# A change to a kernel

A Trainium2 kernel in raw Bass. Each change is traced through the code before it is run; then its result is given, and at the end why.

## The inputs

From the reference program:

~~~python
kernel_name = 'mk_xattn_ffn_d2_seqx_r4_5eabf1'
~~~

The reference program's inputs, by name, type and shape:

~~~text
x: float32 [16, 256, 256]
ctx_1024: float32 [16, 256, 256]
mask_1x1xSxS2_if1: int32 [1, 1, 256, 256]
L0_xattn_Wq: float32 [256, 256]
L0_xattn_bq: float32 [256]
L0_xattn_Wk: float32 [256, 256]
L0_xattn_bk: float32 [256]
L0_xattn_Wv: float32 [256, 256]
L0_xattn_bv: float32 [256]
L0_xattn_Wo: float32 [256, 256]
L0_xattn_bo: float32 [256]
L0_ffn_router_w: float32 [256, 16]
L0_ffn_router_b: float32 [16]
L0_ffn_gate_up_proj: float32 [16, 256, 512]
L0_ffn_gate_up_bias: float32 [16, 512]
L0_ffn_down_proj: float32 [16, 256, 256]
L0_ffn_down_bias: float32 [16, 256]
L1_xattn_Wq: float32 [256, 256]
L1_xattn_bq: float32 [256]
L1_xattn_Wk: float32 [256, 256]
L1_xattn_bk: float32 [256]
L1_xattn_Wv: float32 [256, 256]
L1_xattn_bv: float32 [256]
L1_xattn_Wo: float32 [256, 256]
L1_xattn_bo: float32 [256]
L1_ffn_w_gate: int32 [768, 256]
L1_ffn_w_up: int32 [768, 256]
L1_ffn_w_down: int32 [256, 768]
~~~

## The kernel

This version passes the check below. Parts that the changes do not touch are left out, as marked.

~~~python
from contextlib import ExitStack
import numpy as np
import concourse.bass as bass
from concourse import mybir
ALU = mybir.AluOpType
ACT = mybir.ActivationFunctionType
F32 = mybir.dt.float32
F32R = mybir.dt.float32r
F16 = mybir.dt.float16
BF16 = mybir.dt.bfloat16
I32 = mybir.dt.int32
U32 = mybir.dt.uint32
AX_X = mybir.AxisListType.X
P = 128
D = 256
KC = D // P
TOKENS = 4096
H = 16
E = 16
DH = D // H
UNIT = 256
UNITS = TOKENS // UNIT
QT = UNIT // P
# ... lines 24 to 36 left out
def attention(nc, tag, x_in, x_out, ctx_t, w, masks, query_rows, key_rows):
    with ExitStack() as ctx:
        def sb(name, shape, dt=F32):
            return ctx.enter_context(nc.sbuf_tensor(f"{tag}_{name}", shape, dt))
# ... lines 41 to 48 left out
        ps_s = ctx.enter_context(nc.psum_tensor(f"{tag}_ps_s", [P, 2, QT, UNIT], F32))
        ps_t = ctx.enter_context(nc.psum_tensor(f"{tag}_ps_t", [P, 2, QT, UNIT], F32))
        ps_o = ctx.enter_context(nc.psum_tensor(f"{tag}_ps_o", [P, 2, 2, UNIT], F32))
        ps_a = ctx.enter_context(nc.psum_tensor(f"{tag}_ps_a", [P, 2, UNIT], F32))
# ... lines 53 to 57 left out
        wo = sb("wo", [P, 2, 4, D], F32R)
# ... lines 59 to 64 left out
        if masks:
            mraw = sb("mraw", [P, 2, QT, UNIT], I32)
            mbias = sb("mbias", [P, 2, QT, UNIT], BF16)
        half = sb("half", [P, QT])
        xin = sb("xin", [P, 2, QT, D])
        xbo = sb("xbo", [P, 2, QT, D])
# ... lines 71 to 75 left out
        v1 = sb("v1", [P, 2, QT, H, 32])
        stats = sb("stats", [P, QT, 6])
        mv = sb("mv", [P, QT, 2])
        rstd = sb("rstd", [P, QT])
        xn = sb("xn", [P, QT, D])
# ... lines 81 to 83 left out
        mx = sb("mx", [P, QT, H])
        mt = sb("mt", [H, 2, UNIT], F16)
        pt = sb("pt", [P, 8, QT, span])
        rec = sb("rec", [P, UNIT])
        recs = sb("recs", [P, UNIT])
        an = sb("an", [P, 2, UNIT])
        ahi = sb("ahi", [P, 4, UNIT], F32R)
        alo = sb("alo", [P, 4, UNIT], F32R)
        yout = sb("yout", [P, 2, QT, D])
# ... lines 93 to 102 left out
        weights = [(w[name], dst, w_raw[:, 2 * n:2 * n + (4 if name == "wo" else 2)], scale if name == "wq" else 1.0)
                   for n, (name, dst) in enumerate((("wq", wq), ("wk", wk), ("wv", wv), ("wo", wo)))]
        def load_unit(sp, u, b):
            for q, view in enumerate(x_in(u)):
                sp.dma_start(xin[:, b, q], view).then_inc(x_loaded[b], 16)
            sp.dma_start(cin[:, b], ctx_t(u)).then_inc(ctx_loaded[b], 16)
        with nc.Block() as block:
            @block.sync
            def _(sp):
                for n, (src, dst, raw, by) in enumerate(weights):
# ... lines 113 to 127 left out
            def _(act):
                for n, (src, dst, raw, by) in enumerate(weights):
# ... lines 130 to 142 left out
            def _(dve):
                nc.vector.memset(ks[:], 0.0).then_inc(ks_set, 1)
                for n, (src, dst, raw, by) in enumerate(weights):
# ... lines 146 to 152 left out
        c1 = CREDIT
        stats_done = sem("stats_done"); mv_done = sem("mv_done"); rs1 = sem("rs1"); rstd_done = sem("rstd_done")
        xn_done = sem("xn_done"); xt_done = sem("xt_done"); xhi_done = sem("xhi_done"); xlo_done = sem("xlo_done")
        chi_done = sem("chi_done"); clo_done = sem("clo_done"); xbo_done = sem("xbo_done")
# ... lines 157 to 160 left out
        ml_done = sem("ml_done"); m_stacked = sem("m_stacked")
        st_done = sem("st_done"); exp_done = sem("exp_done"); pv_done = sem("pv_done")
        rec_done = sem("rec_done"); recs_done = sem("recs_done"); an_done = sem("an_done")
        ahi_done = sem("ahi_done"); alo_done = sem("alo_done"); alo3_done = sem("alo3_done"); wo_done = sem("wo_done"); y_done = sem("y_done")
        stored = [sem("stored0"), sem("stored1")]
        counters = {
            "act": [xhi_done, qh_done, kh_done, mh_done, exp_done, ahi_done],
            "dve": [stats_done, mv_done, xlo_done, ql_done, kl_done, v1_done, max_done, ml_done,
                    rec_done, recs_done, an_done, alo3_done, y_done],
# ... lines 170 to 183 stand in the diff
        with nc.Block() as block:
            @block.sync
            def _(sp):
                def load(u, b):
                    sp.wait_ge(xn_done, c1 + 2 * (u - 1))
                    sp.wait_ge(xbo_done, c1 + u - 1)
                    sp.sem_inc(apart, 1)
# ... lines 191 to 197 stand in the diff
                            sp.sem_inc(apart, 1)
                        for n in (0, 2, 1):
                            sp.wait_ge(ql_done if n == 1 else qh_done, c1 + u + 3)
                            sp.dma_start(qs[32 * n:32 * n + 32, b].rearrange("d (j m) t -> d j (m t)", m=2),
                                         nat[:, n % 2].rearrange("p m t -> p (m t)")).then_inc(qs_stacked, 16)
                        for n in (0, 1, 2):
# ... lines 204 to 208 left out
                                             ).then_inc(ks_stacked, 16)
                    if s:
                        for i, done in ((0, mh_done), (1, ml_done)):
                            sp.wait_ge(done, c1 + u + 2)
                            row = rows_s + 2 * i
                            sp.dma_start(qs[row:row + 2, 1 - b], mt[:, i, :]).then_inc(m_stacked, 16)
# ... lines 215 to 241 stand in the diff
                    if not p:
                        for g in range(3 if t else 0):
                            part_low(g)
                        return
                    n = u + 2
# ... lines 247 to 249 left out
                    nc.gpsimd.tensor_scalar(rstd[:], mv[:, :, 1], EPS, None, ALU.add).then_inc(rs1, 1)
# ... lines 251 to 255 left out
                    for q in range(QT):
# ... lines 257 to 267 left out
                    pool.wait_ge(y_done, c1 + n - 1)
                    for q in range(QT):
                        last = nc.gpsimd.tensor_tensor(xbo[:, b, q], xin[:, b, q], bo[:], ALU.add)
                    last.then_inc(xbo_done, 1)
                run_units(pool, step)
# ... lines 273 to 279 stand in the diff
                        nc.scalar.activation(pt[:, h % 8], ps_t[:, h % 2, :, 0:span], ACT.Exp).then_inc(exp_done, 1)
                    def part_high(g):
                        act.wait_ge(an_done, c1 + 4 * u + g + 1)
                        act.wait_ge(wo_done, c1 + u)
                        nc.scalar.copy(ahi[:, g], an[:, g % 2]).then_inc(ahi_done, 1)
                    def project_high(part, done, ps, bias, high_done):
# ... lines 286 to 289 left out
                        for m in range(2):
                            last = nc.scalar.activation(nat[:, part, m], ps[:, m], ACT.Identity, bias=bias[:, m:m + 1])
                        last.then_inc(high_done, 1)
                    for step_h in range(H + LAG):
                        if t and step_h < H:
                            exps(step_h)
                        if p and step_h == 8:
                            act.wait_ge(xt_done, c1 + u + 3)
                            act.wait_ge(q_done, c1 + u + 2)
                            nc.scalar.copy(xhi[:], ps_a[:]).then_inc(xhi_done, 1)
                        if p and step_h == 12:
# ... lines 301 to 329 stand in the diff
                            dve.wait_ge(alo_done, c1 + 3 * u)
                            dve.wait_ge(alo3_done, c1 + u)
                        else:
                            dve.wait_ge(alo_done, c1 + 3 * u + g - 1)
                        nc.vector.tensor_tensor(an[:, g % 2], ps_o[:, g % 2, g // 2], recs[:], ALU.mult).then_inc(an_done, 1)
                    def project_low(part, hi_done, ps, bias, stacked, lo_done):
# ... lines 336 to 338 left out
                        for m in range(2):
                            last = nc.vector.scalar_tensor_tensor(nat[:, part, m], ps[:, m], bias[:, m:m + 1],
                                                                  nat[:, part - 1, m], ALU.add, ALU.subtract)
                        last.then_inc(lo_done, 1)
                    for step_h in range(H + LAG):
                        h = step_h - LAG
# ... lines 345 to 349 left out
                        if p and step_h == 1:
                            dve.wait_ge(x_loaded[b], (n - b) * 16 + 32)
                            for q in range(QT):
                                nc.vector.bn_stats(stats[:, q], xin[:, b, q]).then_inc(stats_done, 1)
                            for q in range(QT):
# ... lines 355 to 358 left out
                        if p and step_h == 10:
                            dve.wait_ge(xhi_done, c1 + n + 1)
                            dve.wait_ge(q_done, c1 + n)
                            nc.vector.tensor_tensor(xlo[:], ps_a[:], xhi[:].bitcast(F32), ALU.subtract).then_inc(xlo_done, 1)
                        if p and step_h == 13:
# ... lines 364 to 371 stand in the diff
                            dve.wait_ge(m_stacked, 32 * (u + 1))
# ... lines 373 to 379 stand in the diff
                        dve.wait_ge(v_done, c1 + n + 1)
                        if t:
                            dve.wait_ge(pv_done, c1 + 4 * u + 4)
                        for q in range(QT):
                            last = nc.vector.tensor_tensor(v1[:, b, q, :, 0:DH],
# ... lines 385 to 399 stand in the diff
                start(pe, counters["pe"])
                def three(out, pairs):
                    ops = [(x, y) for ah, al, bh, bl in pairs for x, y in ((ah, bh), (ah, bl), (al, bh))]
# ... lines 403 to 409 stand in the diff
                        pe.wait_ge(an_done, c1 + 4 * u + g - 1)
                        for kt in range(QT):
                            for j in range(4):
                                h = 4 * g + j
                                out = ps_o[32 * j:32 * j + 32, g % 2, g // 2]
# ... lines 415 to 417 left out
                                else:
                                    last = nc.tensor.matmul(out, v1[:, b, kt, h], pt[:, h % 8, kt],
                                                            start=kt == 0, stop=kt == QT - 1, tile_position=(0, 32 * j))
                        last.then_inc(pv_done, 1)
                    for step_h in range(H + LAG):
                        if t and step_h < H:
                            h = step_h
# ... lines 425 to 428 left out
                            for k in range(QT):
                                if masks:
                                    nc.tensor.matmul(ps_t[:, h % 2, k], ident16[:], mbias[:, 1, k], start=True, stop=False)
                                seen = slice(k * P, k * P + P) if kinds else slice(0, UNIT)
# ... lines 433 to 439 left out
                        if s and step_h >= LAG:
                            h = step_h - LAG
# ... lines 442 to 445 left out
                            pe.wait_ge(max_done, c1 + 16 * (u + 1) + h - 1)
                            for q in range(QT):
                                if masks:
                                    nc.tensor.matmul(ps_s[:, h % 2, q], ident16[:], mbias[:, 0, q], start=True, stop=False)
                                seen = slice(q * P, q * P + P) if kinds else slice(0, UNIT)
# ... lines 451 to 456 stand in the diff
                            pe.wait_ge(xn_done, c1 + 2 * n + 2)
                            pe.wait_ge(y_done, c1 + u)
                            pe.wait_ge(ml_done, c1 + u + 1)
                            for q in range(QT):
                                for c in range(KC):
                                    last = nc.tensor.transpose(ps_a[:, c, q * P:q * P + P], xn[:, q, c * P:c * P + P], ident[:])
                            last.then_inc(xt_done, 1)
                        if p and step_h == 11:
                            pe.wait_ge(xlo_done, c1 + n + 1)
                            for m in range(2):
                                cols = slice(m * P, m * P + P)
                                last = three(ps_a[:, m], [(wq[:, 0, c, cols], wq[:, 1, c, cols], xhi[:, c], xlo[:, c]) for c in range(KC)])
                            last.then_inc(q_done, 1)
                        if p and step_h == 13:
                            pe.wait_ge(clo_done, c1 + n + 1)
                            pe.wait_ge(v1_done, c1 + n)
                            for m in range(2):
                                cols = slice(m * P, m * P + P)
                                last = three(ps_b[:, m], [(wk[:, 0, c, cols], wk[:, 1, c, cols], chi[:, b, c], clo[:, b, c]) for c in range(KC)])
                            last.then_inc(k_done, 1)
                    if s:
                        pe.wait_ge(max_done, c1 + 16 * (u + 1) + 16)
                        pe.wait_ge(ql_done, c1 + n + 1 if p else c1 + n)
                        pe.wait_ge(y_done, c1 + u)
                        for q in range(QT):
                            last = nc.tensor.transpose(ps_a[0:H, 0, q * P:q * P + P], mx[:, q, :], ident[:])
                        last.then_inc(mtr_done, 1)
                    if p:
                        pe.wait_ge(kl_done, c1 + n + 1)
                        for q in range(QT):
# ... lines 487 to 503 stand in the diff
    T = TOKENS // P
    C = 4
    CH = T // C
    K = 4
    R = SLOT_ROWS
# ... lines 509 to 512 left out
    with ExitStack() as ctx:
        def sb(name, shape, dt=F32):
            return ctx.enter_context(nc.sbuf_tensor(f"ex_{name}", shape, dt))
        def sem(name):
            return ctx.enter_context(nc.semaphore(f"ex_{name}"))
# ... lines 518 to 527 left out
        with ExitStack() as rctx:
            def rt(name, shape, dt=F32):
                return rctx.enter_context(nc.sbuf_tensor(f"rt_{name}", shape, dt))
            def rsem(name):
                return rctx.enter_context(nc.semaphore(f"rt_{name}"))
# ... lines 533 to 554 left out
            def chunks(eng, step):
                with eng.Fori(0, CH // 2 - 1) as r:
# ... lines 557 to 560 left out
            with nc.Block() as block:
# ... lines 562 to 576 left out
                    def step(u, r, b, more):
                        if more:
                            sp.wait_ge(xn_done, u * C + C)
                            load(u + 2, b)
                        for n in range(2 if more or b == 0 else 0):
                            sp.wait_ge(w_lo, u * 4 + 2 * n + 2)
                            sp.sem_inc(apart, 1)
                            load_weights(u * 2 + n + 2, n)
                        sp.wait_ge(hi_done, u + 1)
                        sp.sem_inc(apart, 1)
                        sp.wait_ge(lo_done, CREDIT + u + 1)
                        sp.sem_inc(apart, 1)
                        sp.dma_start(rows_dram[bass.ds(u * C * P, C * P), :].rearrange("(q p) d -> p q d", p=P),
                                     xh[:, b].rearrange("p q a d -> p q (a d)")).then_inc(h_stored[b], 16)
# ... lines 591 to 594 left out
                def _(pool):
# ... lines 596 to 611 left out
                    def step(u, r, b, more):
                        pool.wait_ge(mv_done, u * C + C)
                        pool.sem_inc(apart, 1)
                        nc.gpsimd.tensor_scalar(rstd[:], mv[:, :, 1], EPS, None, ALU.add).then_inc(var_done, 1)
                        pool.wait_ge(var_done, u + 1)
                        nc.gpsimd.tensor_tensor(rstd[:], rstd[:], half[:], ALU.pow).then_inc(rstd_done, 1)
                        pool.wait_ge(hi_done, u + 1)
                        nc.gpsimd.tensor_tensor(xh[:, b, :, 1], xn[:, b], xh[:, b, :, 0], ALU.subtract).then_inc(lo_done, 1)
# ... lines 620 to 622 left out
                def _(dve):
# ... lines 624 to 627 left out
                    nc.vector.tensor_scalar(g_bias[:, :, 2:4], g_bias[:, :, 2:4], WS, None, ALU.add)
                    dve.sem_inc(lg_added, CREDIT)
                    def choose(u, b):
                        dve.wait_ge(lg_done, CREDIT + u + 1)
                        nc.vector.tensor_tensor(logits[:], ps_l[:, b, 0:C * E].rearrange("p (q e) -> p q e", e=E),
                                                rb[:].unsqueeze(1).to_broadcast([P, C, E]), ALU.add).then_inc(lg_added, 1)
# ... lines 634 to 669 left out
                    with dve.Fori(1, CH // 2) as r:
# ... lines 671 to 675 left out
                    def step(u, r, b, more):
                        for n in range(2):
                            e = u * 2 + n
                            act.wait_ge(w_loaded[n], u * 32 + 32)
                            nc.scalar.activation(gu_hi[:, bass.ds(e, 1)].rearrange("p o c n -> p (o c) n"), raw[:, n, 0:KC], ACT.Copy, scale=WS).then_inc(w_hi, 1)
                            nc.scalar.activation(dn_hi[:, bass.ds(e, 1)].rearrange("p o c n -> p (o c) n"), raw[:, n, KC].rearrange("p (c n) -> p c n", c=KC), ACT.Copy, scale=WS).then_inc(w_hi, 1)
                        act.wait_ge(xn_done, u * C + C)
                        act.wait_ge(h_stored[b], r * 16 + 16)
                        nc.scalar.copy(xh[:, b, :, 0], xn[:, b]).then_inc(hi_done, 1)
                        act.wait_ge(xt_done, CREDIT + u + 1)
                        nc.scalar.copy(xt[:], ps_x[:]).then_inc(xt_copied, 1)
# ... lines 687 to 693 left out
                    def step(u, r, b, more):
                        pe.wait_ge(xn_done, u * C + C)
                        for q in range(C):
                            for c in range(KC):
                                last = nc.tensor.transpose(ps_x[:, c, q * P:q * P + P], xn[:, b, q, c * P:c * P + P], ident[:])
                        last.then_inc(xt_done, 1)
                        pe.wait_ge(xt_copied, u + 1)
                        pe.wait_ge(lg_added, CREDIT + u - 1)
                        for q in range(C):
                            for c in range(KC):
                                last = nc.tensor.matmul(ps_l[:, b, q * E:q * E + E], xt[:, c, q * P:q * P + P], rw[:, c], start=c == 0, stop=c == KC - 1)
                        last.then_inc(lg_done, 1)
# ... lines 706 to 720 left out
            with nc.Block() as block:
                @block.vector
                def _(dve):
# ... lines 724 to 736 left out
                    then(nc.vector.reciprocal(total[:], total[:]))
# ... lines 738 to 743 left out
                    then(nc.vector.tensor_tensor_scan(upto[:].rearrange("p e t -> p (e t)"), carry[:].rearrange("p e t -> p (e t)"),
                                                      prod[:, 0:T // K].rearrange("p a k e -> p (a k e)"), 0.0, ALU.mult, ALU.add))
# ... lines 746 to 748 left out
                    then(nc.vector.tensor_tensor_scan(end[:], one_e[:], tiles[:], 0.0, ALU.mult, ALU.add))
# ... lines 750 to 752 left out
                    then(nc.vector.tensor_tensor(rank[:], rank[:], ps_r[:, 1].rearrange("p (t e) -> p t e", e=E), ALU.add))
                    then(nc.vector.tensor_tensor(rank[:], rank[:], first[:].unsqueeze(1).to_broadcast([P, T, E]), ALU.add))
# ... lines 755 to 776 left out
                    then(nc.vector.tensor_scalar(tokenf[:], ps_t[:, 0:NH], float(TOKENS // 2), None, ALU.add))
# ... lines 778 to 804 left out
        with ExitStack() as cctx:
            def cb(name, shape, dt=F32):
                return cctx.enter_context(nc.sbuf_tensor(f"cp_{name}", shape, dt))
            def csem(name):
                return cctx.enter_context(nc.semaphore(f"cp_{name}"))
# ... lines 810 to 817 left out
            yout = cb("yout", [P, 2, 2, D])
            idx_set = csem("idx_set"); xt_done = csem("xt_done"); xt_copied = csem("xt_copied"); gu_done = csem("gu_done")
            gate_done = csem("gate_done"); up_done = csem("up_done"); upg_done = csem("upg_done"); sg_done = csem("sg_done")
            act_done = csem("act_done"); ahi_done = csem("ahi_done"); alo_done = csem("alo_done")
            y_done = csem("y_done"); y_copied = csem("y_copied")
            gathered = [csem("gathered0"), csem("gathered1")]; stored = [csem("stored0"), csem("stored1")]
            def run(eng, counts, step):
                for s in counts:
                    eng.sem_inc(s, CREDIT)
                for i in range(-3, 2):
                    step(i, i % 2)
                with eng.Fori(1, TILES // 2 - 2) as r:
# ... lines 830 to 833 left out
            def live(i, ahead):
                return not isinstance(i, int) or 0 <= i + ahead < TILES
# ... lines 836 to 845 left out
            with nc.Block() as block:
                @block.sync
                def _(sp):
                    def step(i, b):
                        if live(i, -2):
                            sp.wait_ge(y_copied, at(i - 2))
                            sp.sem_inc(apart, 1)
                            sp.dma_start(y_dram[bass.ds((i - 2) * R, R), :].rearrange("(q p) d -> p q d", p=P), yout[:, b]).then_inc(stored[b], 16)
                    for s in stored:
                        sp.sem_inc(s, PAIR_CREDIT)
                    run(sp, [], step)
                    for b in range(2):
                        sp.wait_ge(stored[b], at_store(TILES - 2 + b, b))
                @block.gpsimd
                def _(pool):
                    def step(i, b):
                        if live(i, 3):
                            n = 1 - b
                            pool.wait_ge(idx_set, at(i + 3))
                            pool.wait_ge(xt_done, at(i + 1))
                            pool.sem_inc(apart, 1)
                            for h in range(2):
                                nc.gpsimd.indirect_dma_start(rows[:, n, h], None, rows_dram[:, :],
                                                             bass.IndirectOffsetOnAxis(ap=slot_token[:, n, h:h + 1], axis=0)).then_inc(gathered[n], 16)
                        if live(i, 0):
                            pool.wait_ge(ahi_done, at(i))
                            pool.wait_ge(y_done, at(i - 2))
                            nc.gpsimd.tensor_tensor(a_lo[:, b], act_f[:, b], a_hi[:, b], ALU.subtract).then_inc(alo_done, 1)
                    run(pool, [alo_done], step)
                @block.vector
                def _(dve):
                    def step(i, b):
                        if live(i, 3):
                            n = 1 - b
                            if live(i, 1):
                                dve.wait_ge(gathered[n], at_gather(i + 1, n))
                            nc.vector.tensor_copy(slot_token[:, n], token[:, bass.ds(i * 2 + 6, 2)]).then_inc(idx_set, 1)
                        if live(i, 0):
                            e = expert_of(i, mybir.EngineType.DVE)
                            dve.wait_ge(gu_done, at(i))
                            for m in range(2):
                                nc.vector.tensor_scalar(gate[:, b, m], ps_g[:, b, m], g_bias[:, bass.ds(e, 1), m], LIMIT * WS, ALU.add, ALU.min).then_inc(gate_done, 1)
                            for m in range(2):
                                nc.vector.tensor_scalar(up[:, b, m], ps_g[:, b, 2 + m], g_bias[:, bass.ds(e, 1), 2 + m], (1 - LIMIT) * WS, ALU.add, ALU.max).then_inc(up_done, 1)
                            dve.wait_ge(up_done, at(i, 2))
                            nc.vector.scalar_tensor_tensor(up[:, b], up[:, b], (1 + LIMIT) * WS, gate[:, b], ALU.min, ALU.mult).then_inc(upg_done, 1)
                            dve.wait_ge(upg_done, at(i))
                            dve.wait_ge(sg_done, at(i))
                            dve.wait_ge(alo_done, at(i - 2))
                            nc.vector.scalar_tensor_tensor(act_f[:, b], up[:, b], 1.0 / (WS * WS), sg[:, b], ALU.mult, ALU.mult).then_inc(act_done, 1)
                    run(dve, [idx_set, gate_done, up_done, upg_done, act_done], step)
                @block.scalar
                def _(act):
                    def step(i, b):
                        if live(i, 1):
                            act.wait_ge(xt_done, at(i + 1))
                            act.wait_ge(gu_done, at(i - 1))
                            nc.scalar.copy(xt[:, 1 - b], ps_x[:, 1 - b]).then_inc(xt_copied, 1)
                        if live(i, 0):
                            act.wait_ge(gate_done, at(i, 2))
                            act.wait_ge(act_done, at(i - 2))
                            nc.scalar.activation(sg[:, b], gate[:, b], ACT.Sigmoid, scale=ALPHA / WS).then_inc(sg_done, 1)
                            act.wait_ge(act_done, at(i))
                            act.wait_ge(y_done, at(i - 2))
                            nc.scalar.copy(a_hi[:, b], act_f[:, b]).then_inc(ahi_done, 1)
                        if live(i, -2):
                            act.wait_ge(y_done, at(i - 2))
                            act.wait_ge(stored[b], at_store(i - 4, b))
                            nc.scalar.activation(yout[:, b], ps_y[:, b], ACT.Copy, scale=1.0 / WS).then_inc(y_copied, 1)
                    run(act, [xt_copied, sg_done, ahi_done, y_copied], step)
                @block.tensor
                def _(pe):
                    def step(i, b):
                        if live(i, 1):
# ... lines 920 to 922 left out
                            for part in range(2):
                                for c in range(KC):
                                    for h in range(2):
                                        last = nc.tensor.transpose(ps_x[:, n, part, c, h * P:h * P + P], rows[:, n, h, part * D + c * P:part * D + c * P + P], ident16[:])
                            last.then_inc(xt_done, 1)
                        if live(i, 0):
# ... lines 929 to 933 left out
                            for m in range(4):
                                ops = [(wt, part, c) for c in range(KC) for wt, part in ((gu_hi, 0), (gu_hi, 1), (gu_lo, 0))]
                                for n, (wt, part, c) in enumerate(ops):
                                    last = nc.tensor.matmul(ps_g[:, b, m], wt[:, bass.ds(e, 1), c, m * P:m * P + P].rearrange("p o n -> p (o n)"),
                                                            xt[:, b, part, c], start=n == 0, stop=n == len(ops) - 1)
                            last.then_inc(gu_done, 1)
                        if live(i, -2):
                            e = expert_of(i - 2, mybir.EngineType.PE)
                            pe.wait_ge(alo_done, at(i - 2))
                            pe.wait_ge(y_copied, at(i - 4))
                            for h in range(2):
                                ops = [(a, wt, c) for c in range(KC) for a, wt in ((a_hi, dn_hi), (a_hi, dn_lo), (a_lo, dn_hi))]
                                for n, (a, wt, c) in enumerate(ops):
                                    last = nc.tensor.matmul(ps_y[:, b, h], a[:, b, c, h * P:h * P + P], wt[:, bass.ds(e, 1), c].rearrange("p o n -> p (o n)"),
                                                            start=n == 0, stop=n == len(ops) - 1)
                            last.then_inc(y_done, 1)
                    run(pe, [xt_done, gu_done, y_done], step)
        with ExitStack() as mctx:
            def mb(name, shape, dt=F32):
                return mctx.enter_context(nc.sbuf_tensor(f"cb_{name}", shape, dt))
            def msem(name):
                return mctx.enter_context(nc.semaphore(f"cb_{name}"))
# ... lines 956 to 960 left out
            stored = [msem("stored0"), msem("stored1")]
            slot_set = msem("slot_set"); sc_set = msem("sc_set"); sct_done = msem("sct_done"); sct_copied = msem("sct_copied"); bias_done = msem("bias_done"); added = msem("added")
            def tiles_of(eng, counts, step):
                for s in counts:
                    eng.sem_inc(s, CREDIT)
                step(0, 0, True)
                step(1, 1, True)
                with eng.Fori(1, T // 2) as r:
                    for b in range(2):
                        step(r * 2 + b, b, False)
            with nc.Block() as block:
                @block.sync
                def _(sp):
                    def load(t, b):
                        sp.dma_start(xin[:, b], x_in[bass.ds(t * P, P), :]).then_inc(x_loaded[b], 16)
                    def store(t, b):
                        sp.wait_ge(added, t * 5 + (CREDIT + 5))
                        sp.sem_inc(apart, 1)
                        sp.dma_start(x_out[bass.ds(t * P, P), :], acc[:, b]).then_inc(stored[b], 16)
                    for b in range(2):
                        load(b, b)
                    with sp.Fori(0, T // 2 - 1) as r:
# ... lines 983 to 987 left out
                    for b in range(2):
                        sp.wait_ge(stored[b], 8 * T)
                @block.gpsimd
                def _(pool):
                    def step(t, b, fresh):
                        pool.wait_ge(slot_set, t + (CREDIT + 1))
                        pool.wait_ge(added, t * 5 + (CREDIT - 5))
                        pool.sem_inc(apart, 1)
                        for k in range(K):
                            nc.gpsimd.indirect_dma_start(picked[:, b, k], None, y_dram[:, :],
                                                         bass.IndirectOffsetOnAxis(ap=slot[:, b, k:k + 1], axis=0)).then_inc(picked_done[b], 16)
                    tiles_of(pool, [], step)
                @block.vector
                def _(dve):
                    def set_slots(t, b):
                        nc.vector.tensor_copy(slot[:, b], pos[:, bass.ds(t, 1)].rearrange("p o k -> p (o k)")).then_inc(slot_set, 1)
                    def step(t, b, last):
                        dve.wait_ge(x_loaded[b], (t - b) * 8 + 16)
                        dve.wait_ge(bias_done, t + (CREDIT + 1))
                        if not (isinstance(t, int) and t < 2):
                            dve.wait_ge(stored[b], (t - b) * 8)
                        nc.vector.tensor_tensor(acc[:, b], xin[:, b], ps_d[:, b, 0:D], ALU.add).then_inc(added, 1)
                        dve.wait_ge(picked_done[b], (t - b) * 32 + 64)
                        for k in range(K):
                            dve.wait_ge(added, t * 5 + (CREDIT + 1 + k))
                            nc.vector.scalar_tensor_tensor(acc[:, b], picked[:, b, k], wts[:, bass.ds(t, 1), k], acc[:, b], ALU.mult, ALU.add).then_inc(added, 1)
                        if not last:
                            set_slots(t + 2, b)
# ... lines 1016 to 1021 left out
                    with dve.Fori(1, T // 2 - 1) as r:
# ... lines 1023 to 1028 left out
                    def step(t, b, fresh):
                        act.wait_ge(sct_done, t + (CREDIT - 1))
                        nc.scalar.copy(sc[:, b], scores[:, bass.ds(t, 1)].rearrange("p o e -> p (o e)")).then_inc(sc_set, 1)
                        act.wait_ge(sct_done, t + (CREDIT + 1))
                        act.wait_ge(bias_done, t + (CREDIT - 1))
                        nc.scalar.copy(sct[:, b], ps_s[0:E, b, 0:P]).then_inc(sct_copied, 1)
# ... lines 1035 to 1037 left out
                    def step(t, b, fresh):
                        pe.wait_ge(sc_set, t + (CREDIT + 1))
                        pe.wait_ge(sct_copied, t + (CREDIT - 1))
                        nc.tensor.transpose(ps_s[0:E, b, 0:P], sc[:, b], ident[:]).then_inc(sct_done, 1)
                        pe.wait_ge(sct_copied, t + (CREDIT + 1))
                        pe.wait_ge(added, t * 5 + (CREDIT - 5))
                        nc.tensor.matmul(ps_d[:, b, 0:D], sct[:, b], d_bias[:], start=True, stop=True).then_inc(bias_done, 1)
                    tiles_of(pe, [sct_done, bias_done], step)
def gated_ffn(nc, x_in, x_out, w):
    U = 512
    UN = TOKENS // U
    QT = U // P
    HC = 768 // P
    S = float(np.float32(1.0 / 127.0))
    with ExitStack() as ctx:
        def sb(name, shape, dt=F32):
            return ctx.enter_context(nc.sbuf_tensor(f"ff_{name}", shape, dt))
        def sem(name):
            return ctx.enter_context(nc.semaphore(f"ff_{name}"))
# ... lines 1057 to 1064 left out
        ident = sb("ident", [P, P]); half = sb("half", [P, QT])
        xin = sb("xin", [P, 2, QT, D])
        xres = sb("xres", [P, 2, QT, D])
        stats = sb("stats", [P, QT, 6]); mv = sb("mv", [P, QT, 2]); rstd = sb("rstd", [P, QT])
        xn = sb("xn", [P, QT, D])
# ... lines 1070 to 1072 left out
        yout = sb("yout", [P, 2, QT, D])
# ... lines 1074 to 1079 left out
        with nc.Block() as block:
# ... lines 1081 to 1093 left out
            def _(act):
                for n, (hi, lo) in enumerate(parts):
# ... lines 1096 to 1105 left out
            def _(dve):
                for n, (hi, lo) in enumerate(parts):
# ... lines 1108 to 1113 left out
        c1 = CREDIT
# ... lines 1115 to 1118 left out
        hlo_done = sem("hlo_done"); y_done = sem("y_done"); out_done = sem("out_done")
        stored = [sem("stored0"), sem("stored1")]
        counters = {
# ... lines 1122 to 1124 left out
            "pe": [xt_done, gu_done, y_done],
        }
        def start(eng, sems):
            for s in sems:
                eng.sem_inc(s, CREDIT)
        def run_units(eng, step):
            step(-1, 1, True, False, False)
            step(0, 0, True, True, False)
            with eng.Fori(0, UN // 2 - 1) as r:
                step(r * 2 + 1, 1, True, True, True)
                step(r * 2 + 2, 0, True, True, True)
            step(UN - 1, 1, False, True, True)
            step(UN, 0, False, False, True)
        with nc.Block() as block:
            @block.sync
            def _(sp):
                def step(u, b, more, here, d):
                    if more:
                        sp.wait_ge(xn_done, c1 + 4 * (u + 1))
                        sp.dma_start(xin[:, b], x_in(u + 2)).then_inc(x_loaded[b], 16)
                    if here:
                        sp.wait_ge(out_done, c1 + 4 * (u - 1))
                        sp.dma_start(xres[:, b], x_in(u)).then_inc(res_loaded[b], 16)
                    if d:
                        sp.wait_ge(out_done, c1 + 4 * u)
                        sp.dma_start(x_out(u - 1), yout[:, 1 - b]).then_inc(stored[1 - b], 16)
                for b in range(2):
                    sp.sem_inc(stored[b], 16)
# ... lines 1153 to 1160 left out
                for b in range(2):
                    sp.wait_ge(stored[b], 16 + 16 * (UN // 2))
            @block.gpsimd
            def _(pool):
                start(pool, counters["pool"])
                def step(u, b, n, g, d):
                    def low(j):
                        pool.wait_ge(hhi_done, c1 + 6 * u + j + 1)
                        nc.gpsimd.tensor_tensor(hlo[:, b, j], hf[:, j % 2], hhi[:, b, j].bitcast(F32), ALU.subtract).then_inc(hlo_done, 1)
                    for j in range(HC):
                        if g:
                            low(j)
                        if n and j == 0:
                            pool.wait_ge(mv_done, c1 + 4 * (u + 1) + 4)
                            pool.wait_ge(xn_done, c1 + 4 * (u + 1))
                            pool.sem_inc(apart, 1)
                            nc.gpsimd.tensor_scalar(rstd[:], mv[:, :, 1], EPS, None, ALU.add).then_inc(rs1, 1)
                            pool.wait_ge(rs1, c1 + u + 2)
                            nc.gpsimd.tensor_tensor(rstd[:], rstd[:], half[:], ALU.pow).then_inc(rstd_done, 1)
                run_units(pool, step)
            @block.scalar
            def _(act):
                start(act, counters["act"])
                def step(u, b, n, g, d):
# ... lines 1185 to 1188 left out
                    def high(j):
                        act.wait_ge(hf_done, c1 + 6 * u + j + 1)
                        if j == 0:
                            act.wait_ge(y_done, c1 + 4 * (u - 1))
# ... lines 1193 to 1207 left out
            def _(dve):
                start(dve, counters["dve"])
                def step(u, b, n, g, d):
                    m = u + 1
                    for j in range(HC):
# ... lines 1213 to 1235 left out
                        if d and j >= 2:
                            t = j - 2
                            dve.wait_ge(y_done, c1 + 4 * (u - 1) + t + 1)
                            if t == 0:
                                dve.wait_ge(res_loaded[1 - b], (u - 1 - (1 - b)) * 8 + 16)
                                if isinstance(u, int):
                                    if (u - 1) // 2 > 0:
                                        dve.wait_ge(stored[1 - b], 16 + 16 * ((u - 1) // 2))
                                else:
                                    dve.wait_ge(stored[1 - b], 16 + (u - 1 - (1 - b)) * 8)
                            nc.vector.scalar_tensor_tensor(yout[:, 1 - b, t], ps_y[:, t % 2, 0:D], S * S, xres[:, 1 - b, t],
                                                           ALU.mult, ALU.add).then_inc(out_done, 1)
                run_units(dve, step)
            @block.tensor
            def _(pe):
                start(pe, counters["pe"])
                def step(u, b, n, g, d):
                    for j in range(HC):
# ... lines 1254 to 1263 left out
                        if d and 1 <= j <= 4:
# ... lines 1265 to 1267 left out
                            toks = slice((j - 1) * P, j * P)
# ... lines 1269 to 1272 left out
                            last.then_inc(y_done, 1)
# ... lines 1274 to 1312 left out
def layout(i):
# ... lines 1314 to 1326 left out
    for layer in ("L0", "L1"):
# ... lines 1328 to 1331 left out
        wo = np.zeros((H, 2, DH, D), np.float32)
# ... lines 1333 to 1357 left out
~~~

## The check

Each version is built for the chip and then run in the instruction-level simulator with its race detector on. The run must end, and the outputs must be finite and agree with the reference within bounds. A version can fail by a data race, a semaphore race, a deadlock, NaN or inf, wrong values, a read of memory that it has not written, or a refusal by the build. The simulator fills memory that was never written with NaN and refuses most reads of bytes that still belong to an earlier tile.

## Change 1, to the kernel above

~~~diff
--- before.py
+++ after.py
@@ -170,14 +170,16 @@
             "pool": [rs1, rstd_done, xn_done, chi_done, clo_done, xbo_done, alo_done],
             "pe": [xt_done, q_done, k_done, v_done, s_done, mtr_done, st_done, pv_done, wo_done],
         }
-        def run_units(eng, step):
-            step(-2, 0, False, False, True)
-            step(-1, 1, False, True, True)
-            with eng.Fori(0, UNITS // 2 - 1) as r:
-                step(r * 2, 0, True, True, True)
-                step(r * 2 + 1, 1, True, True, True)
-            step(UNITS - 2, 0, True, True, False)
-            step(UNITS - 1, 1, True, False, False)
+        def run_units(eng, step, ahead=2):
+            def peeled(u):
+                step(u, u % 2, 0 <= u < UNITS, 0 <= u + 1 < UNITS, u + 2 < UNITS, 0 <= u - 1)
+            for u in range(-2, 2):
+                peeled(u)
+            with eng.Fori(1, (UNITS - ahead) // 2) as r:
+                for b in range(2):
+                    step(r * 2 + b, b, True, True, True, True)
+            for u in range(UNITS - ahead, UNITS + 1):
+                peeled(u)
         def start(eng, sems):
             for s in sems:
                 eng.sem_inc(s, CREDIT)
@@ -191,7 +193,11 @@
                     sp.wait_ge(clo_done, c1 + u - 1)
                     sp.sem_inc(apart, 1)
                     load_unit(sp, u, b)
-                def step(u, b, t, s, p):
+                def step(u, b, t, s, p, o):
+                    if o:
+                        sp.wait_ge(y_done, c1 + u)
+                        for q, view in enumerate(x_out(u - 1)):
+                            sp.dma_start(view, yout[:, 1 - b, q]).then_inc(stored[1 - b], 16)
                     if p:
                         if t:
                             sp.wait_ge(st_done, c1 + 16 * u + 16)
@@ -215,27 +221,15 @@
                     if p:
                         if not isinstance(u, int) or u + 4 < UNITS:
                             load(u + 4, b)
-                    if t:
-                        sp.wait_ge(y_done, c1 + u + 1)
-                        for q, view in enumerate(x_out(u)):
-                            sp.dma_start(view, yout[:, b, q]).then_inc(stored[b], 16)
                 for b in range(2):
                     sp.sem_inc(stored[b], 16)
-                step(-2, 0, False, False, True)
-                step(-1, 1, False, True, True)
-                with sp.Fori(0, UNITS // 2 - 2) as r:
-                    step(r * 2, 0, True, True, True)
-                    step(r * 2 + 1, 1, True, True, True)
-                step(UNITS - 4, 0, True, True, True)
-                step(UNITS - 3, 1, True, True, True)
-                step(UNITS - 2, 0, True, True, False)
-                step(UNITS - 1, 1, True, False, False)
+                run_units(sp, step, 4)
                 for b in range(2):
                     sp.wait_ge(stored[b], 16 + 32 * (UNITS // 2))
             @block.gpsimd
             def _(pool):
                 start(pool, counters["pool"])
-                def step(u, b, t, s, p):
+                def step(u, b, t, s, p, o):
                     def part_low(g):
                         pool.wait_ge(ahi_done, c1 + 4 * u + g + 1)
                         nc.gpsimd.tensor_tensor(alo[:, g], an[:, g % 2], ahi[:, g].bitcast(F32), ALU.subtract).then_inc(alo_done, 1)
@@ -273,7 +267,7 @@
             @block.scalar
             def _(act):
                 start(act, counters["act"])
-                def step(u, b, t, s, p):
+                def step(u, b, t, s, p, o):
                     def exps(h):
                         act.wait_ge(st_done, c1 + 16 * u + h + 1)
                         act.wait_ge(pv_done, c1 + 4 * u + h // 4 - 1)
@@ -301,29 +295,33 @@
                             project_high(0, q_done, ps_a, bq, qh_done)
                         if p and step_h == 14:
                             project_high(2, k_done, ps_b, bk, kh_done)
-                        if t and step_h in (7, 11, 15):
-                            part_high((step_h - 7) // 4)
+                        if t and step_h in (10, 14):
+                            part_high((step_h - 10) // 4)
                     if s:
                         act.wait_ge(mtr_done, c1 + u + 2)
                         if t:
                             act.wait_ge(m_stacked, 32 * (u + 1))
                         nc.scalar.activation(mt[:, 0, :], ps_a[0:H, 0, :], ACT.Copy, scale=1.0 / MSTEP).then_inc(mh_done, 1)
                     if t:
+                        part_high(2)
                         part_high(3)
                 run_units(act, step)
             @block.vector
             def _(dve):
                 start(dve, counters["dve"])
-                def step(u, b, t, s, p):
+                def step(u, b, t, s, p, o):
                     n = u + 2
-                    def normalise(g):
+                    def invert(g, part):
                         dve.wait_ge(pv_done, c1 + 4 * u + g + 1)
                         dve.wait_ge(recs_done, c1 + 4 * u + g)
-                        nc.vector.reciprocal(rec[:], ps_o[:, g % 2, g // 2]).then_inc(rec_done, 1)
-                        dve.wait_ge(rec_done, c1 + 4 * u + g + 1)
+                        cols = slice(part * P, part * P + P)
+                        nc.vector.reciprocal(rec[:, cols], ps_o[:, g % 2, g // 2, cols]).then_inc(rec_done, 1)
+                    def spread(g):
+                        dve.wait_ge(rec_done, c1 + 8 * u + 2 * g + 2)
                         dve.wait_ge(an_done, c1 + 4 * u + g)
                         dve.sem_inc(apart, 1)
                         nc.vector.stream_shuffle(recs[:], rec[:], [16 + i % 16 for i in range(32)]).then_inc(recs_done, 1)
+                    def weigh(g):
                         dve.wait_ge(recs_done, c1 + 4 * u + g + 1)
                         dve.wait_ge(ahi_done, c1 + 4 * u + g - 1)
                         if g < 2:
@@ -364,8 +362,21 @@
                             project_low(1, qh_done, ps_a, bq, qs_stacked, ql_done)
                         if p and step_h == 15:
                             project_low(3, kh_done, ps_b, bk, ks_stacked, kl_done)
-                        if t and step_h in (6, 10, 14):
-                            normalise((step_h - 6) // 4)
+                        if t and step_h >= 6:
+                            g = (step_h - 6) // 4
+                            if step_h % 4 == 2:
+                                invert(g, 0)
+                            elif step_h % 4 == 3:
+                                invert(g, 1)
+                            elif step_h % 4 == 0:
+                                spread(g)
+                            else:
+                                weigh(g)
+                        if o and step_h == 3:
+                            dve.wait_ge(wo_done, c1 + u)
+                            dve.wait_ge(xbo_done, c1 + u)
+                            dve.wait_ge(stored[1 - b], (u - 2 + b) * 16 + 16)
+                            nc.vector.tensor_tensor(yout[:, 1 - b], ps_a[:], xbo[:, 1 - b], ALU.add).then_inc(y_done, 1)
                     if s:
                         dve.wait_ge(mh_done, c1 + u + 2)
                         if t:
@@ -373,7 +384,10 @@
                         nc.vector.scalar_tensor_tensor(mt[:, 1, :], ps_a[0:H, 0, :], 1.0 / MSTEP, mt[:, 0, :],
                                                        ALU.mult, ALU.subtract).then_inc(ml_done, 1)
                     if t:
-                        normalise(3)
+                        invert(3, 0)
+                        invert(3, 1)
+                        spread(3)
+                        weigh(3)
                         dve.wait_ge(ahi_done, c1 + 4 * u + 4)
                         nc.vector.tensor_tensor(alo[:, 3], an[:, 1], ahi[:, 3].bitcast(F32), ALU.subtract).then_inc(alo3_done, 1)
                     if p:
@@ -385,15 +399,6 @@
                                                            ps_b[:, q].rearrange("p (h d) -> p h d", d=DH),
                                                            bv[:].rearrange("p (h d) -> p h d", d=DH), ALU.add)
                         last.then_inc(v1_done, 1)
-                    if t:
-                        dve.wait_ge(wo_done, c1 + u + 1)
-                        dve.wait_ge(xbo_done, c1 + u + 1)
-                        if isinstance(u, int):
-                            if u >= 2:
-                                dve.wait_ge(stored[b], 16 + 32 * (u // 2))
-                        else:
-                            dve.wait_ge(stored[b], 16 + (u - b) * 16)
-                        nc.vector.tensor_tensor(yout[:, b], ps_a[:], xbo[:, b], ALU.add).then_inc(y_done, 1)
                 run_units(dve, step)
             @block.tensor
             def _(pe):
@@ -403,7 +408,7 @@
                     for i, (x, y) in enumerate(ops):
                         last = nc.tensor.matmul(out, x, y, start=i == 0, stop=i == len(ops) - 1)
                     return last
-                def step(u, b, t, s, p):
+                def step(u, b, t, s, p, o):
                     n = u + 2
                     def values(g):
                         pe.wait_ge(exp_done, c1 + 16 * u + 4 * g + 4)
@@ -451,6 +456,17 @@
                                 last = nc.tensor.matmul(ps_s[:, h % 2, q, 0:span], qs[0:rows_s, 1 - b, h // 2, q * P:q * P + P],
                                                         ks[0:rows_s, 1 - b, key_head, seen], start=not masks, stop=True)
                             last.then_inc(s_done, 1)
+                        if o and step_h == 2:
+                            pe.wait_ge(ml_done, c1 + u + 1 if t else c1 + u)
+                            pe.wait_ge(alo_done, c1 + 3 * u)
+                            for q in range(QT):
+                                toks = slice(q * P, q * P + P)
+                                for g in range(4):
+                                    if g == 3 and q == 0:
+                                        pe.wait_ge(alo3_done, c1 + u)
+                                    for i, (x, y) in enumerate(((ahi, 0), (ahi, 1), (alo, 0))):
+                                        last = nc.tensor.matmul(ps_a[:, q], x[:, g, toks], wo[:, y, g], start=g + i == 0, stop=g + i == 5)
+                            last.then_inc(wo_done, 1)
                         if t and step_h == H + LAG - 1:
                             values(3)
                         if p and step_h == 7:
@@ -487,17 +503,6 @@
                             toks = slice(q * P, q * P + P)
                             last = three(ps_b[:, q], [(chi[:, b, c, toks], clo[:, b, c, toks], wv[:, 0, c], wv[:, 1, c]) for c in range(KC)])
                         last.then_inc(v_done, 1)
-                    if t:
-                        pe.wait_ge(ml_done, c1 + u + 2 if s else c1 + u + 1)
-                        pe.wait_ge(alo_done, c1 + 3 * u + 3)
-                        for q in range(QT):
-                            toks = slice(q * P, q * P + P)
-                            for g in range(4):
-                                if g == 3 and q == 0:
-                                    pe.wait_ge(alo3_done, c1 + u + 1)
-                                for i, (x, y) in enumerate(((ahi, 0), (ahi, 1), (alo, 0))):
-                                    last = nc.tensor.matmul(ps_a[:, q], x[:, g, toks], wo[:, y, g], start=g + i == 0, stop=g + i == 5)
-                        last.then_inc(wo_done, 1)
                 run_units(pe, step)
         clear(nc, sems)
 def routed_experts(nc, x_in, x_out, w):
~~~

### Trace

1. Hunks in order.
- `run_units(eng, step, ahead=2)`: peels u = -2..1, a Fori, then UNITS-ahead..UNITS, and adds a flag `o`.
- SP: the store moves to the start of the next step. It touches `yout[:, 1 - b]`, `stored[1 - b]` and `y_done`.
- SP loop: `run_units(sp, step, 4)`.
- Pool: signature only.
- ACT: `part_high` 0 and 1 move to step_h 10 and 14; 2 moves after the loop.
- DVE: `normalise` splits into `invert` (two halves of `rec`), `spread` and `weigh`; `rec_done` counts 8 per unit. The y addition moves to step_h 3 of the next step.
- PE: the wo product into `ps_a` moves to step_h 2 of the next step.

2. Trips. UNITS = 4096/256 = 16. With ahead=2, Fori(1, 7) gives units 2..13, and 14, 15, 16 are peeled. With ahead=4, Fori(1, 6) gives 2..11, then 12..16. At u=-2 only p holds; at -1, s and p; at 0, t, s, p; at 1 all four. At 14 it is t, s, o; at 15 t, o; at 16 o alone. Python's -1 % 2 is 1, so the buffers agree. SP loads u+4: the Fori reaches 15, and for 12 and 13 `u + 4 < UNITS` is false. Every unit gets one store, at steps 1..16. The final wait 16 + 32*8 = 272 is the credit plus eight units of two DMAs.

3. Counts of the moved y. `wo_done` at step u is the u-th increment, so `c1 + u` is unit u-1. `xbo_done, c1 + u` covers unit u-1. `stored[1 - b], (u - 2 + b) * 16 + 16` gives: u=1, b=1: 16, the credit; u=2, b=0: 16; u=3, b=1: 48 = 16+32, unit 0 stored; u=16, b=0: 240 = 16+7*32, units 1..13 of buffer 1. A further store to that buffer comes only after this y, so the count is a full total, as the Trainium skill's DMA page requires for "all data landed".

4. Is the wo product ordered against the other users of the `ps_a` bank ([2, 256] fp32, exactly 2 KiB)? At step u, PE waits `ml_done, c1 + u + 1 if t else c1 + u`. The s part of step u-1 makes ml count u+1, and mh comes before ml. At u=16 the total is 16 = c1+u. Next, step_h 7 waits `y_done, c1 + u`, which is the y of this same step, and the mx transposes wait for it also. For middle trips both sides close.

5. The tail is narrower. Step 15 has neither p nor s, so nothing on PE waits for y of unit 14 before wo of unit 15 at step 16. But `alo_done, c1 + 48` needs the pool's third alo of unit 15, which needs `ahi_done`, which needs `an_done` from `weigh(2)` on DVE. That weigh follows the y of step_h 3 on the same engine. The skill gives the VectorE queue as strict FIFO, and its DRAIN keeps the next op from starting until the pipe is empty. The printed code also signals two DVE ops by the last alone (`last.then_inc(v1_done, 1)`). The read of `ps_a` is therefore over.

6. Accumulation: start at g=i=0 only, stop at g+i=5 only (g=3, i=2). The q=1 start clears bits of the whole bank, but the q=0 group has ended by then. The skill's rule about two open groups is not touched.

7. `ahi` and `alo` now live into the next step. `part_high` waits `wo_done, c1 + u`, which means units through u-1 consumed; `part_low` and alo3 follow ahi. PE's reads wait `alo_done` 3u and `alo3_done` u, and ahi lies behind those. No overwrite is left open.

8. The split of normalise. For group g, `rec_done` before it is 8u+2g, and `spread` waits 8u+2g+2: both halves. `invert` waits `recs_done` 4u+g, so the shuffle of g-1 has read `rec`. `spread` waits `an_done` 4u+g, so `recs` is free. `weigh` waits `recs_done` 4u+g+1. `ps_o[:, g % 2, g // 2, cols]` is held until an: `values(g)` waits `an_done, c1 + 4 * u + g - 1`, that is group g-2, which shares its bank. All 256 columns of `rec` are written before the shuffle reads them.

9. Step numbers: 6,7,8,9 serve g=0; 10..13 g=1; 14..17 g=2. This needs H+LAG = 18, so LAG = 2. The definition of LAG is in the omitted lines. A smaller LAG would lose weigh(2); a larger one would run g=3 twice. The printed text does not contradict 2.

10. Does pool's `y_done, c1 + n - 1` = c1+u+1 now close a cycle? It waits for y of unit u, made on DVE in step u+1 at step_h 3. That needs PE step_h 2 of step u+1, which needs alo 3(u+1) from pool step u and alo3 from DVE. The printed tail of the pool step holds only xbo after this wait, so every part_low is ahead of it. `mv`, `rstd` and `xn` of step u come earlier too. The wait is late, not circular.

11. SP's load in step u waits `xbo_done` c1+u+3, so it also waits for that y. The y needs the store of unit u-2, issued at the start of SP step u-1, ahead. The qs, ks and mt copies of step u precede the load; x for DVE step u+1 (unit u+3) was loaded in step u-1. The new store wait at SP's start needs only DVE step_h 3. This chain has an exit.

12. ACT's later part_high. At 10 it waits weigh(0), DVE 9; xhi at ACT 8 and q at ACT 12 stay in order with DVE 10 and 13. At 14 it comes after `project_high(2, ...)`, and an 1 comes from DVE 13, whose project_low needs qh from ACT 12. After the loop, mh needs PE's mtr, which needs all maxima in the DVE loop; weigh(2) needs ahi 4u+1 and alo 3u+1, both due from ACT 10. weigh(3) needs ahi 4u+2, ACT 14. Then part_high(2), part_high(3), then alo3. No cycle among the printed lines.

13. One dependence lies in omitted pool lines: ahi 1 now follows k_done, hence `clo_done` at PE 13, and ahi 0 follows xt, hence xn. If pool ran part_low(0) before xn, or part_low(1) before clo, it would hang. The printed order shows rstd first, then a loop over q. Nothing printed shows a part_low ahead of clo, so no failure can be claimed.

14. Weighing: counts, buffers, banks and trips agree; the remaining exposure is a hang through the hidden pool order or LAG. The riskiest new access is the wo write to `ps_a` at step_h 2, closed by `pe.wait_ge(ml_done, c1 + u + 1 if t else c1 + u)` and, at the tail, by `pe.wait_ge(alo_done, c1 + 3 * u)`. The forecast is that the version should pass.

Verdict before the run: it passes the check (chance of passing: 77 in 100).

### Result

The version passed the check.

## Why change 1 passed

A near version deadlocked:

~~~text
DeadlockException: Deadlock detected!
simulate(): machine quiescent with 42 timeline(s) still parked — deadlock:
  core 0 I-1448: parked on SemWait { wait: SyncWait { sync_type: semaphore, id: 128, ant_name: Some("l0_qh_done"), wait_mode: sem_ge_imm, wait_value: Some(19), wait_reg: None }, receive_overhead_ns: 11 }
  core 0 I-179: parked on SemWait { wait: SyncWait { sync_type: semaphore, id: 141, ant_name: Some("l0_st_done"), wait_mode: sem_ge_imm, wait_value: Some(32), wait_reg: None }, receive_overhead_ns: 0 }
[cut]
~~~

From that version to this one:

~~~diff
--- before.py
+++ after.py
@@ -296,6 +296,6 @@
                         if p and step_h == 14:
                             project_high(2, k_done, ps_b, bk, kh_done)
-                        if t and step_h in (7, 11, 15):
-                            part_high((step_h - 7) // 4)
+                        if t and step_h in (10, 14):
+                            part_high((step_h - 10) // 4)
                     if s:
                         act.wait_ge(mtr_done, c1 + u + 2)
@@ -304,4 +304,5 @@
                         nc.scalar.activation(mt[:, 0, :], ps_a[0:H, 0, :], ACT.Copy, scale=1.0 / MSTEP).then_inc(mh_done, 1)
                     if t:
+                        part_high(2)
                         part_high(3)
                 run_units(act, step)
~~~

The place most easily broken is where ACT runs `part_high`, relative to the later `weigh`. On DVE at step_h 13, `project_low(1, qh_done, ...)` stands before `weigh(1)`, and ACT produces qh at step_h 12. `if t and step_h in (10, 14)` puts `part_high(1)` after that: ACT 12, DVE 13, ACT 14, no circle.

The near version used `(7, 11, 15)`. ACT at 11 waited for `an_done` group 1, which DVE makes at 13 behind its qh wait, while ACT's qh lay behind that same wait at 12. The message fits. With `c1` = 16 (inferred), qh 19 is the count for u=0, n=2, and st_done 32 fits SP's `c1 + 16 * u + 16`. SP also waits for qh 19, but it waits for st_done first, so the qh waiter is likely DVE. The ACT line is likely in the cut part.

`(7, 11, 15)` was safe in the kernel before the change because `normalise(1)` ran whole at DVE step_h 10, ahead of 13. Moving group 2 after the loop is safe too: `weigh(2)` is at DVE 17, ahead of DVE's mh wait.

The rule behind it is that ACT and DVE each issue in order, so a wait blocks everything behind it.

On a chip. No chip run of this version is shown, and a pass in the simulator leaves that open.

The trace in hindsight. Step 12 decided it: "an 1 comes from DVE 13, whose project_low needs qh from ACT 12" names the edge that deadlocked the near version.

Step 5 overstates: "its DRAIN keeps the next op from starting until the pipe is empty"; the VectorE page adds that a next op which is not held starts earlier. Program order on DVE still carries its conclusion in the simulator.

Step 4 writes "16 = c1+u" and drops the credit: 16 increments on top of `c1` make c1 + 16, which is what PE waits for at u=16. The other counts recheck, including 240, 272 and 48. Step 9 (LAG) and step 13 (hidden pool order) rested on left-out lines; the pass settles that neither hangs this version. Step 14 ranks the wo write as riskiest, though the near run shows `part_high` was.

To carry over. When one engine's work is split and delayed to later loop steps, recheck each consumer's step on the other engines: no in-order queue may wait for the delayed result ahead of an instruction that the delaying engine must wait for first.
